# TensorE schedule of the fast path: layer 0 and layer 1 aggregation over more PSUM banks, and an early start on the first layer 3 chunk

A Trainium2 kernel in raw Bass, reviewed for correctness before it was run.

## The reference

~~~python
import numpy as np
import jax
import jax.numpy as jnp
def _softmax(x, axis=-1):
    return jax.nn.softmax(x, axis=axis)
def _gelu(x):
    return jax.nn.gelu(x, approximate=True)
def _silu(x):
    return jax.nn.silu(x)
def _sigmoid(x):
    return jax.nn.sigmoid(x)
def _layernorm(x, axis=-1, eps=1e-05):
    m = jnp.mean(x, axis=axis, keepdims=True)
    v = jnp.var(x, axis=axis, keepdims=True)
    return (x - m) / jnp.sqrt(v + eps)
def _scatter_add(tgt, idx, src, axis=0):
    return tgt.at[idx].add(src)
def _segment_sum(src, seg, n):
    return jax.ops.segment_sum(src, seg, n)
kernel_name = 'mk_adj_resnorm_d4_adj_r2_83c81e'
def setup_inputs(seed: int=0):
    np.random.seed(seed)
    _w = jnp.asarray
    def _rec_inputs():
        import jax
        import jax.numpy as jnp
        _gk = jax.random.key(seed)
        x = -0.0005207 + 1.001 * jax.random.normal(jax.random.fold_in(_gk, 1), (4096, 128), jnp.float32)
        _a = jax.random.bernoulli(jax.random.fold_in(_gk, 2), 0.00390625, (4096, 4096))
        _a = jnp.logical_or(_a, jnp.swapaxes(_a, -1, -2))
        _af = _a.astype(jnp.float32)
        adj = _af
        return (x, adj)
    x, adj = _rec_inputs()
    def _L0_gnn_setup():
        import jax, jax.numpy as jnp
        import numpy as np
        N = 4096
        IN = 128
        OUT = 128
        EDGE_P = 0.004
        key = jax.random.key(seed)
        k1, k2, k3, k4 = jax.random.split(key, 4)
        node_feats = jax.random.normal(k1, (N, IN), dtype=jnp.float32)
        a = (jax.random.uniform(k2, (N, N)) < EDGE_P).astype(jnp.float32)
        adj_matrix = jnp.maximum(a, a.T)
        W = jax.random.normal(k3, (OUT, IN), dtype=jnp.float32) / np.float32(np.sqrt(IN))
        b = jax.random.normal(k4, (OUT,), dtype=jnp.float32) * 0.01
        return {'node_feats': node_feats, 'adj_matrix': adj_matrix, 'W': W, 'b': b}
    _L0_gnn_all = _L0_gnn_setup()
    _L0_gnn_in = {k: v for k, v in _L0_gnn_all.items() if k in ('W', 'b')}
    del _L0_gnn_all
    def _L1_gnn_setup():
        import jax, jax.numpy as jnp
        import numpy as np
        N = 4096
        D = 128
        DENSITY = 0.02
        key = jax.random.key(seed)
        k1, k2, k3, k4 = jax.random.split(key, 4)
        inputs = jax.random.normal(k1, (N, D), dtype=jnp.float32)
        vals = jax.random.uniform(k2, (N, N), dtype=jnp.float32, minval=0.1, maxval=1.0)
        mask = jax.random.uniform(k3, (N, N), dtype=jnp.float32) < DENSITY
        adj = jnp.where(mask, vals, 0.0)
        H_v = 0.1 * jax.random.normal(k4, (D, 1), dtype=jnp.float32)
        return {'inputs': inputs, 'adj': adj, 'H_v': H_v}
    _L1_gnn_all = _L1_gnn_setup()
    _L1_gnn_in = {k: v for k, v in _L1_gnn_all.items() if k in ('H_v',)}
    del _L1_gnn_all
    def _L2_gnn_setup():
        import jax, jax.numpy as jnp
        import numpy as np
        N = 4096
        D = 128
        CUTOFF = 1.0
        MU = 1.0
        SIGMA = 0.5
        def sensitivity(r, mu, sigma):
            return jnp.exp(-(1.0 / r - 1.0 / mu) ** 2 / (2.0 * sigma * sigma))
        key = jax.random.key(seed)
        k_z, k_d, k_w = jax.random.split(key, 3)
        z = jax.random.normal(k_z, (N, D), dtype=jnp.float32)
        dist_matrix = jax.random.uniform(k_d, (N, N), dtype=jnp.float32) * 2.0 + 0.05
        W = jax.random.normal(k_w, (D, D), dtype=jnp.float32)
        B = jnp.zeros((D,), dtype=jnp.float32)
        return {'z': z, 'dist_matrix': dist_matrix, 'W': W, 'B': B}
    _L2_gnn_all = _L2_gnn_setup()
    _L2_gnn_in = {k: v for k, v in _L2_gnn_all.items() if k in ('W', 'B')}
    del _L2_gnn_all
    def _L3_gnn_setup():
        import jax, jax.numpy as jnp
        import numpy as np
        from jax import lax
        D_MODEL = 128
        D_STATE = 16
        D_CONV = 4
        EXPAND = 2
        D_INNER = EXPAND * D_MODEL
        DT_RANK = (D_MODEL + 15) // 16
        N = 2048
        EPS = 1e-05
        def _mamba(h, w_in, conv_w, conv_b, w_xp, w_dt, b_dt, A_log, D_skip, w_out):
            L = h.shape[0]
            xz = h @ w_in
            xc, z = (xz[:, :D_INNER], xz[:, D_INNER:])
            xpad = jnp.pad(xc, ((D_CONV - 1, 0), (0, 0)))
            xconv = sum((xpad[k:k + L] * conv_w[:, k] for k in range(D_CONV))) + conv_b
            u = jax.nn.silu(xconv)
            dbc = u @ w_xp
            dt = jax.nn.softplus(dbc[:, :DT_RANK] @ w_dt + b_dt)
            B = dbc[:, DT_RANK:DT_RANK + D_STATE]
            C = dbc[:, DT_RANK + D_STATE:]
            A = -jnp.exp(A_log)
            dA = jnp.exp(dt[:, :, None] * A[None])
            dBu = dt[:, :, None] * B[:, None, :] * u[:, :, None]
            def step(hst, inp):
                dAt, dBut, Ct = inp
                hst = dAt * hst + dBut
                return (hst, hst @ Ct)
            _, ys = lax.scan(step, jnp.zeros((D_INNER, D_STATE), h.dtype), (dA, dBu, C))
            y = ys + u * D_skip
            y = y * jax.nn.silu(z)
            return y @ w_out
        key = jax.random.key(seed)
        ks = jax.random.split(key, 16)
        x = jax.random.normal(ks[0], (N, D_MODEL), dtype=jnp.float32)
        a = jax.random.uniform(ks[1], (N, N), dtype=jnp.float32)
        adj = a / a.sum(axis=1, keepdims=True)
        s = lambda fi, fo: 1.0 / np.sqrt(fi)
        gcn_w = jax.random.uniform(ks[2], (D_MODEL, D_MODEL), jnp.float32, -s(D_MODEL, 0), s(D_MODEL, 0))
        gcn_b = jnp.zeros((D_MODEL,), jnp.float32)
        ln_g = jnp.ones((D_MODEL,), jnp.float32)
        ln_b = jnp.zeros((D_MODEL,), jnp.float32)
        w_in = jax.random.normal(ks[3], (D_MODEL, 2 * D_INNER), jnp.float32) * s(D_MODEL, 0)
        conv_w = jax.random.normal(ks[4], (D_INNER, D_CONV), jnp.float32) * s(D_CONV, 0)
        conv_b = jnp.zeros((D_INNER,), jnp.float32)
        w_xp = jax.random.normal(ks[5], (D_INNER, DT_RANK + 2 * D_STATE), jnp.float32) * s(D_INNER, 0)
        w_dt = jax.random.normal(ks[6], (DT_RANK, D_INNER), jnp.float32) * s(DT_RANK, 0)
        b_dt = jnp.log(jnp.expm1(jnp.exp(jax.random.uniform(ks[7], (D_INNER,), jnp.float32, np.log(0.001), np.log(0.1)))))
        A_log = jnp.log(jnp.broadcast_to(jnp.arange(1, D_STATE + 1, dtype=jnp.float32), (D_INNER, D_STATE)))
        D_skip = jnp.ones((D_INNER,), jnp.float32)
        w_out = jax.random.normal(ks[8], (D_INNER, D_MODEL), jnp.float32) * s(D_INNER, 0)
        return dict(x=x, adj=adj, gcn_w=gcn_w, gcn_b=gcn_b, ln_g=ln_g, ln_b=ln_b, w_in=w_in, conv_w=conv_w, conv_b=conv_b, w_xp=w_xp, w_dt=w_dt, b_dt=b_dt, A_log=A_log, D_skip=D_skip, w_out=w_out)
    _L3_gnn_all = _L3_gnn_setup()
    _L3_gnn_in = {k: v for k, v in _L3_gnn_all.items() if k in ('gcn_w', 'gcn_b', 'ln_g', 'ln_b', 'w_in', 'conv_w', 'conv_b', 'w_xp', 'w_dt', 'b_dt', 'A_log', 'D_skip', 'w_out')}
    del _L3_gnn_all
    return {'x': x, 'adj': adj, 'L0_gnn_W': _L0_gnn_in['W'], 'L0_gnn_b': _L0_gnn_in['b'], 'L1_gnn_H_v': _L1_gnn_in['H_v'], 'L2_gnn_W': _L2_gnn_in['W'], 'L2_gnn_B': _L2_gnn_in['B'], 'L3_gnn_gcn_w': _L3_gnn_in['gcn_w'], 'L3_gnn_gcn_b': _L3_gnn_in['gcn_b'], 'L3_gnn_ln_g': _L3_gnn_in['ln_g'], 'L3_gnn_ln_b': _L3_gnn_in['ln_b'], 'L3_gnn_w_in': _L3_gnn_in['w_in'], 'L3_gnn_conv_w': _L3_gnn_in['conv_w'], 'L3_gnn_conv_b': _L3_gnn_in['conv_b'], 'L3_gnn_w_xp': _L3_gnn_in['w_xp'], 'L3_gnn_w_dt': _L3_gnn_in['w_dt'], 'L3_gnn_b_dt': _L3_gnn_in['b_dt'], 'L3_gnn_A_log': _L3_gnn_in['A_log'], 'L3_gnn_D_skip': _L3_gnn_in['D_skip'], 'L3_gnn_w_out': _L3_gnn_in['w_out']}
def reference(x, adj, L0_gnn_W, L0_gnn_b, L1_gnn_H_v, L2_gnn_W, L2_gnn_B, L3_gnn_gcn_w, L3_gnn_gcn_b, L3_gnn_ln_g, L3_gnn_ln_b, L3_gnn_w_in, L3_gnn_conv_w, L3_gnn_conv_b, L3_gnn_w_xp, L3_gnn_w_dt, L3_gnn_b_dt, L3_gnn_A_log, L3_gnn_D_skip, L3_gnn_w_out):
    import jax
    import jax.numpy as jnp
    def _L0_gnn_ref(node_feats, adj_matrix, W, b):
        import jax, jax.numpy as jnp
        import numpy as np
        N = 4096
        IN = 128
        OUT = 128
        EDGE_P = 0.004
        n = adj_matrix.shape[0]
        adj = adj_matrix + jnp.eye(n, dtype=adj_matrix.dtype)
        deg = jnp.sum(adj, axis=1)
        dinv = jnp.where(deg > 0, deg ** (-0.5), 0.0)
        adj_norm = dinv[:, None] * adj * dinv[None, :]
        x = node_feats @ W.T + b
        mean = jnp.mean(x, axis=0, keepdims=True)
        std = jnp.std(x, axis=0, ddof=1, keepdims=True)
        x = (x - mean) / (std + 1e-06)
        return adj_norm @ x
    def _L1_gnn_ref(inputs, adj, H_v):
        import jax, jax.numpy as jnp
        import numpy as np
        N = 4096
        D = 128
        DENSITY = 0.02
        scores = jnp.squeeze(inputs @ H_v, -1)
        mask = adj != 0.0
        logits = adj * scores[None, :]
        neg = jnp.asarray(jnp.finfo(logits.dtype).min, logits.dtype)
        logits = jnp.where(mask, logits, neg)
        m = jnp.max(logits, axis=1, keepdims=True)
        e = jnp.where(mask, jnp.exp(logits - m), 0.0)
        s = jnp.sum(e, axis=1, keepdims=True)
        weights = e / jnp.where(s > 0, s, 1.0)
        return weights @ inputs
    def _L2_gnn_ref(z, dist_matrix, W, B):
        import jax, jax.numpy as jnp
        import numpy as np
        N = 4096
        D = 128
        CUTOFF = 1.0
        MU = 1.0
        SIGMA = 0.5
        def sensitivity(r, mu, sigma):
            return jnp.exp(-(1.0 / r - 1.0 / mu) ** 2 / (2.0 * sigma * sigma))
        msg = z @ W + B
        sens = sensitivity(dist_matrix, MU, SIGMA)
        weights = jnp.where(dist_matrix < CUTOFF, sens, 0.0)
        return weights @ msg
    def _L3_gnn_ref(x, adj, gcn_w, gcn_b, ln_g, ln_b, w_in, conv_w, conv_b, w_xp, w_dt, b_dt, A_log, D_skip, w_out):
        import jax, jax.numpy as jnp
        import numpy as np
        from jax import lax
        D_MODEL = 128
        D_STATE = 16
        D_CONV = 4
        EXPAND = 2
        D_INNER = EXPAND * D_MODEL
        DT_RANK = (D_MODEL + 15) // 16
        N = 2048
        EPS = 1e-05
        def _mamba(h, w_in, conv_w, conv_b, w_xp, w_dt, b_dt, A_log, D_skip, w_out):
            L = h.shape[0]
            xz = h @ w_in
            xc, z = (xz[:, :D_INNER], xz[:, D_INNER:])
            xpad = jnp.pad(xc, ((D_CONV - 1, 0), (0, 0)))
            xconv = sum((xpad[k:k + L] * conv_w[:, k] for k in range(D_CONV))) + conv_b
            u = jax.nn.silu(xconv)
            dbc = u @ w_xp
            dt = jax.nn.softplus(dbc[:, :DT_RANK] @ w_dt + b_dt)
            B = dbc[:, DT_RANK:DT_RANK + D_STATE]
            C = dbc[:, DT_RANK + D_STATE:]
            A = -jnp.exp(A_log)
            dA = jnp.exp(dt[:, :, None] * A[None])
            dBu = dt[:, :, None] * B[:, None, :] * u[:, :, None]
            def step(hst, inp):
                dAt, dBut, Ct = inp
                hst = dAt * hst + dBut
                return (hst, hst @ Ct)
            _, ys = lax.scan(step, jnp.zeros((D_INNER, D_STATE), h.dtype), (dA, dBu, C))
            y = ys + u * D_skip
            y = y * jax.nn.silu(z)
            return y @ w_out
        h = jax.nn.relu(adj @ x @ gcn_w + gcn_b)
        mu = h.mean(-1, keepdims=True)
        var = h.var(-1, keepdims=True)
        h = (h - mu) * lax.rsqrt(var + EPS) * ln_g + ln_b
        return _mamba(h, w_in, conv_w, conv_b, w_xp, w_dt, b_dt, A_log, D_skip, w_out)
    x = _layernorm(x + _L0_gnn_ref(x, adj, L0_gnn_W, L0_gnn_b), axis=-1)
    x = _layernorm(x + _L1_gnn_ref(x, adj, L1_gnn_H_v), axis=-1)
    x = _layernorm(x + _L2_gnn_ref(x, adj, L2_gnn_W, L2_gnn_B), axis=-1)
    x = _layernorm(x + _L3_gnn_ref(x, adj, L3_gnn_gcn_w, L3_gnn_gcn_b, L3_gnn_ln_g, L3_gnn_ln_b, L3_gnn_w_in, L3_gnn_conv_w, L3_gnn_conv_b, L3_gnn_w_xp, L3_gnn_w_dt, L3_gnn_b_dt, L3_gnn_A_log, L3_gnn_D_skip, L3_gnn_w_out), axis=-1)
    return x
_drawn_inputs = setup_inputs
def setup_inputs(seed=0):
    import zlib
    import numpy as np
    out = dict(_drawn_inputs(seed))
    spreads = {'L2_gnn_B': (0.0, 0.1),
     'L3_gnn_gcn_b': (0.0, 0.34),
     'L3_gnn_ln_g': (1.0, 0.2),
     'L3_gnn_ln_b': (0.0, 0.1),
     'L3_gnn_conv_b': (0.0, 0.1),
     'L3_gnn_D_skip': (1.0, 0.2)}
    factors = {'L0_gnn_b': 8.0}
    for name, (base, spread) in spreads.items():
        noise = np.random.default_rng([zlib.crc32(name.encode()), seed]).standard_normal(out[name].shape)
        drawn = base * np.exp(spread * noise) if base else spread * noise
        out[name] = jnp.asarray(drawn.astype(out[name].dtype))
    for name, factor in factors.items():
        out[name] = (out[name] * factor).astype(out[name].dtype)
    return out
~~~

## The kernel before

This version passed the check below.

Parts that the change does not touch are left out, as marked.

~~~python
from contextlib import ExitStack
import concourse.bass as bass
from concourse import mybir
ALU = mybir.AluOpType
ACT = mybir.ActivationFunctionType
AX_X = mybir.AxisListType.X
F32 = mybir.dt.float32
BF16 = mybir.dt.bfloat16
FP8 = mybir.dt.float8e4
P = 128
N = 4096
D = 128
T = N // P
CH = 512
NC = N // CH
DI = 2 * D
NH = DI // P
S = 16
R = 8
K = 4
EPS = 1e-5
FMAX = 3.4028234663852886e38
ZW = 3 * D + 4
PW = 1024
NP = N // PW
NPIECES = T * NP
BLK = PW // P
S_RANGE = 60.0
AT_SLOTS = 4
# ... lines 30 to 44 left out
def build(nc, x, adj, W0, b0, Hv, W2, B2, gcn_w, gcn_b, ln_g, ln_b, w_in, conv_w, conv_b, w_xp,
          w_dt, b_dt, A_log, D_skip, w_out, out):
    with ExitStack() as ctx:
        def sb(name, shape, dt=F32):
            return ctx.enter_context(nc.sbuf_tensor(name, shape, dt))
        def sem(name):
            return ctx.enter_context(nc.semaphore(name))
        bank = [ctx.enter_context(nc.psum_tensor(f"bank{i}", [P, CH], F32)) for i in range(8)]
# ... lines 53 to 194 left out
        LOADS = [
# ... lines 196 to 209 left out
        ALL_IN = 16 * len(LOADS)
# ... lines 211 to 215 left out
        with nc.Block() as block:
            @block.sync
            def _(sp):
                for dst, src in LOADS:
                    sp.dma_start(dst, src, allow_slow_non_contiguous=True).then_inc(s_in, 16)
                for p in range(NPIECES):
                    k = p % len(slots)
# ... lines 223 to 256 left out
            def _(pe):
# ... lines 258 to 267 left out
                for c in range(NC):
# ... lines 269 to 271 left out
                    nc.tensor.matmul(bank[2 + c % 2][:, :], w0T[:, :], x_scr[:, c * CH:(c + 1) * CH],
                                     start=True, stop=True).then_inc(lin_ps, 1)
                pe.wait_ge(lin_sb, NC)
                def degrees(p):
# ... lines 276 to 283 left out
                for p in range(NPIECES):
# ... lines 285 to 287 left out
                    for b in range(BLK):
                        last = nc.tensor.transpose(bank[p % 4][:, :].bitcast(BF16)[:, b * P:(b + 1) * P],
                                                   q01[:, p % 2, b * P:(b + 1) * P], ident_bf[:, :])
                    last.then_inc(q_tp, 1)
                    if p >= 3:
# ... lines 293 to 295 left out
                pe.wait_ge(mis_col, 1)
                nc.tensor.matmul(bank[7][0:1, 0:1], cs[:, 3:4], half[:, :], start=True, stop=True).then_inc(mis_tot, 1)
            @block.scalar
            def _(act):
# ... lines 300 to 307 left out
                for p in range(NPIECES):
                    act.wait_ge(q_tp, p + 1)
                    nc.scalar.copy(big[:, p * PW:(p + 1) * PW], bank[p % 4][:, :].bitcast(BF16), saturate=False)\
                        .then_inc(at_rdy, 1)
                    if p >= 2 and on_pool(p - 2):
                        a = slots[(p - 2) % len(slots)]
                        act.wait_ge(dif_rdy, pool_pieces.index(p - 2) + 1)
# ... lines 315 to 317 left out
            def _(dve):
# ... lines 319 to 361 left out
                dve.wait_ge(dif_sum, len(pool_pieces))
                nc.vector.tensor_reduce(cs[:, 3:4], miss[:, :], AX_X, ALU.add).then_inc(mis_col, 1)
                dve.wait_ge(mis_tot, 1)
                seq(nc.vector.tensor_scalar(flag[0:1, 0:1], bank[7][0:1, 0:1], 0.0, None, ALU.is_equal))
# ... lines 366 to 369 left out
            return ap.rearrange("p (q d) -> p q d", d=D)
        fast_count = []
        def fast_layer0():
            with nc.Block() as block:
                tmp = [[z2f[:, N + (2 * i + k) * CH:N + (2 * i + k + 1) * CH] for k in range(2)] for i in range(2)]
                @block.gpsimd
                def _(pool):
                    pool.wait_ge(f_dvar, 1)
                    nc.gpsimd.tensor_tensor(st_b[:, :], st_a[:, :], neg_half[:, :], ALU.pow).then_inc(f_dinv, 1)
                    for k in range(NC):
                        pool.wait_ge(f_var, k + 1)
                        nc.gpsimd.tensor_tensor(st_b[:, 4 * k:4 * k + 4], st_a[:, 4 * k:4 * k + 4],
                                                neg_half[:, 0:4], ALU.pow).then_inc(f_rstd, 1)
                    pool.wait_ge(f_rng, 1)
                    nc.gpsimd.partition_all_reduce(srange[:, 2:4], srange[:, 0:2], P,
                                                   bass.bass_isa.ReduceOp.max).then_inc(f_all, 1)
                @block.tensor
                def _(pe):
                    for g in range(NC):
                        if g >= 2:
                            pe.wait_ge(f_res, 2 * (g - 2) + 1)
                        for q in range(4):
                            last = nc.tensor.transpose(bank[g % 2][:, q * P:(q + 1) * P],
                                                       lin[:, (4 * g + q) * P:(4 * g + q + 1) * P], ident[:, :])
                        last.then_inc(f_tp, 1)
                    for r in range(T):
                        b = bank[2 + r % 4]
                        if r >= 4:
                            pe.wait_ge(f_rd, r - 3)
                        for jb in range(T):
                            if r == 0 and jb % 4 == 0:
                                pe.wait_ge(f_z, jb // 4 + 1)
                            nc.tensor.matmul(b[:, 0:3 * D], at8[:, r, jb, :], z1[:, jb, 0:3 * D],
                                             start=(jb == 0), stop=False)
                        nc.tensor.matmul(b[:, 0:3 * D], ident_bf[:, :], z1[:, r, 0:3 * D], start=False, stop=True)\
                            .then_inc(f_mm, 1)
                @block.scalar
                def _(act):
                    for g in range(NC):
                        for part in range(2):
                            act.wait_ge(f_res, 2 * g + 1 + part)
                            nc.scalar.copy(z1[:, 4 * g:4 * g + 4, part * D:(part + 1) * D],
                                           v4(tmp[g % 2][part])).then_inc(f_hi, 1)
                @block.vector
                def _(dve):
                    seq = Chain(dve, fast_seq)
                    seq(nc.vector.tensor_scalar(st_a[:, :], deg[:, :], 1e-37, None, ALU.max))
                    nc.vector.tensor_copy(st_a[:, :], st_a[:, :]).then_inc(f_dvar, 1)
                    dve.wait_ge(f_dinv, 1)
                    seq(nc.vector.scalar_tensor_tensor(out=dinv[:, :], in0=deg[:, :], scalar=0.0, in1=st_b[:, :],
                                                       op0=ALU.is_gt, op1=ALU.mult))
                    for g in range(NC + 1):
                        if g < NC:
                            dve.wait_ge(f_tp, g + 1)
                            if g >= 2:
                                dve.wait_ge(f_z, g - 1)
                            nc.vector.tensor_tensor(v4(tmp[g % 2][0]), v4(bank[g % 2][:, :]),
                                                    bc(dinv[:, 4 * g:4 * g + 4], 4), ALU.mult).then_inc(f_res, 1)
                            dve.wait_ge(f_hi, 2 * g + 1)
                            nc.vector.tensor_tensor(v4(tmp[g % 2][1]), v4(tmp[g % 2][0]),
                                                    z1[:, 4 * g:4 * g + 4, 0:D], ALU.subtract).then_inc(f_res, 1)
                        if g >= 1:
                            k = g - 1
                            dve.wait_ge(f_hi, 2 * k + 2)
                            nc.vector.tensor_tensor(z1[:, 4 * k:4 * k + 4, 2 * D:3 * D], v4(tmp[k % 2][1]),
                                                    z1[:, 4 * k:4 * k + 4, D:2 * D], ALU.subtract).then_inc(f_z, 1)
                    v = [qf[:, i * D:(i + 1) * D] for i in range(2)]
                    def norm(k):
                        dve.wait_ge(f_rstd, k + 1)
                        for q in range(4):
                            r = 4 * k + q
                            nc.vector.tensor_scalar(xs[:, r, :], xs[:, r, :], mvs[:, q, 0:1], st_b[:, r:r + 1],
                                                    ALU.subtract, ALU.mult).then_inc(fast_seq, 1)
                            seq.n += 1
                        dve.wait_ge(fast_seq, seq.base + seq.n)
                        for q in range(4):
                            r = 4 * k + q
                            nc.vector.tensor_tensor_reduce(qf[:, 2 * D:3 * D], xs[:, r, :], hv_bc[:, :], 1.0, 0.0,
                                                           ALU.mult, ALU.add, srow[:, r:r + 1]).then_inc(fast_seq, 1)
                            seq.n += 1
                            dve.wait_ge(fast_seq, seq.base + seq.n)
                    for r in range(T):
                        dve.wait_ge(f_mm, r + 1)
                        seq(nc.vector.tensor_reduce(v[r % 2], bank[2 + r % 4][:, 0:3 * D]
                                                    .rearrange("p (k d) -> p d k", k=3), AX_X, ALU.add))
                        nc.vector.scalar_tensor_tensor(out=xs[:, r, :], in0=v[r % 2], scalar=dinv[:, r:r + 1],
                                                       in1=xs[:, r, :], op0=ALU.mult, op1=ALU.add).then_inc(f_rd, 1)
                        dve.wait_ge(f_rd, r + 1)
                        if r % 4 == 0 and r:
                            norm(r // 4 - 1)
                        seq(nc.vector.bn_stats(bn[:, r % 4, :], xs[:, r, :]))
                        seq(nc.vector.bn_aggr(mvs[:, r % 4, :], bn[:, r % 4, :]))
                        if r % 4 == 3:
                            nc.vector.tensor_scalar(st_a[:, r - 3:r + 1], mvs[:, :, 1], EPS, None, ALU.add)\
                                .then_inc(f_var, 1)
                    norm(NC - 1)
                    seq(nc.vector.tensor_reduce(srange[:, 0:1], srow[:, :], AX_X, ALU.max))
                    seq(nc.vector.tensor_reduce(srange[:, 1:2], srow[:, :], AX_X, ALU.min))
                    nc.vector.tensor_scalar(srange[:, 1:2], srange[:, 1:2], -1.0, None, ALU.mult).then_inc(f_rng, 1)
                    dve.wait_ge(f_all, 1)
                    seq(nc.vector.tensor_tensor(cs[0:1, 1:2], srange[0:1, 2:3], srange[0:1, 3:4], ALU.add))
                    seq(nc.vector.tensor_scalar(flag[0:1, 1:2], cs[0:1, 1:2], S_RANGE, None, ALU.is_le))
                    seq(nc.vector.tensor_scalar(srange[:, 0:1], srange[:, 2:3], -1.0, None, ALU.mult))
                    fast_count.append(seq.n)
        def fast_rest():
            with nc.Block() as block:
                tmp = [[z1f[:, (2 * i + k) * CH:(2 * i + k + 1) * CH] for k in range(2)] for i in range(2)]
                wt = st_a
                @block.gpsimd
                def _(pool):
                    for k in range(2 * NC):
                        pool.wait_ge(g_var, k + 1)
                        nc.gpsimd.tensor_tensor(den1[:, :], mvs[:, :, 1], neg_half[:, 0:4], ALU.pow).then_inc(g_rstd, 1)
                @block.tensor
                def _(pe):
                    for r in range(T):
                        b = bank[r % 4]
                        if r >= 4:
                            pe.wait_ge(g_rd, r - 3)
                        for jb in range(T):
                            if r == 0 and jb % 4 == 0:
                                pe.wait_ge(e_z, jb // 4 + 1)
                            last = nc.tensor.matmul(b[:, 0:ZW - 1], at8[:, r, jb, :], z2[:, jb, 0:ZW - 1],
                                                    start=(jb == 0), stop=(jb == T - 1))
                        last.then_inc(g_mm, 1)
                @block.scalar
                def _(act):
                    nc.scalar.activation(wt[:, :], srow[:, :], ACT.Exp, bias=srange[:, 0:1]).then_inc(f_w, 1)
                    for g in range(NC):
                        for part in range(2):
                            act.wait_ge(e_res, 2 * g + 1 + part)
                            nc.scalar.copy(z2[:, 4 * g:4 * g + 4, part * D:(part + 1) * D],
                                           v4(tmp[g % 2][part])).then_inc(e_hi, 1)
                @block.vector
                def _(dve):
                    seq = Chain(dve, fast_seq)
                    seq.total = seq.base = fast_count[0]
                    dve.wait_ge(f_w, 1)
                    w0, w1 = 3 * D, 3 * D + 1
                    wr = qf[:, 0:T]
                    seq(nc.vector.tensor_copy(z2[:, :, w0], wt[:, :]))
                    seq(nc.vector.tensor_tensor(wr, wt[:, :], z2[:, :, w0], ALU.subtract))
                    seq(nc.vector.tensor_copy(z2[:, :, w1], wr))
                    seq(nc.vector.tensor_tensor(z2[:, :, w1 + 1], wr, z2[:, :, w1], ALU.subtract))
                    for g in range(NC + 1):
                        if g < NC:
                            if g >= 2:
                                dve.wait_ge(e_z, g - 1)
                            nc.vector.tensor_tensor(v4(tmp[g % 2][0]), xs[:, 4 * g:4 * g + 4, :],
                                                    bc(wt[:, 4 * g:4 * g + 4], 4), ALU.mult).then_inc(e_res, 1)
                            dve.wait_ge(e_hi, 2 * g + 1)
                            nc.vector.tensor_tensor(v4(tmp[g % 2][1]), v4(tmp[g % 2][0]),
                                                    z2[:, 4 * g:4 * g + 4, 0:D], ALU.subtract).then_inc(e_res, 1)
                        if g >= 1:
                            k = g - 1
                            dve.wait_ge(e_hi, 2 * k + 2)
                            nc.vector.tensor_tensor(z2[:, 4 * k:4 * k + 4, 2 * D:3 * D], v4(tmp[k % 2][1]),
                                                    z2[:, 4 * k:4 * k + 4, D:2 * D], ALU.subtract).then_inc(e_z, 1)
                    dve.wait_ge(e_z, NC)
                    v = qf[:, 0:D]
                    dd = cs
                    stats = [0]
                    def stat(q, r):
                        seq(nc.vector.bn_stats(bn[:, q, :], xs[:, r, :]))
                        seq(nc.vector.bn_aggr(mvs[:, q, :], bn[:, q, :]))
                    def spread():
                        nc.vector.tensor_scalar(mvs[:, :, 1], mvs[:, :, 1], EPS, None, ALU.add).then_inc(g_var, 1)
                        stats[0] += 1
                        dve.wait_ge(g_rstd, stats[0])
                    def norm(q, r):
                        seq(nc.vector.tensor_scalar(xs[:, r, :], xs[:, r, :], mvs[:, q, 0:1], den1[:, q:q + 1],
                                                    ALU.subtract, ALU.mult))
                    for k in range(NC):
                        for q in range(4):
                            r = 4 * k + q
                            dve.wait_ge(g_mm, r + 1)
                            seq(nc.vector.tensor_reduce(v, bank[r % 4][:, 0:3 * D]
                                                        .rearrange("p (k d) -> p d k", k=3), AX_X, ALU.add))
                            nc.vector.tensor_reduce(dd[:, 0:1], bank[r % 4][:, 3 * D:3 * D + 3], AX_X, ALU.add)\
                                .then_inc(g_rd, 1)
                            dve.wait_ge(g_rd, r + 1)
                            seq(nc.vector.tensor_scalar(dd[:, 1:2], dd[:, 0:1], 0.0, None, ALU.is_le))
                            seq(nc.vector.tensor_tensor(dd[:, 2:3], dd[:, 0:1], dd[:, 1:2], ALU.add))
                            seq(nc.vector.reciprocal(dd[:, 3:4], dd[:, 2:3]))
                            seq(nc.vector.scalar_tensor_tensor(out=xs[:, r, :], in0=v, scalar=dd[:, 3:4],
                                                               in1=xs[:, r, :], op0=ALU.mult, op1=ALU.add))
                            stat(q, r)
                        spread()
                        for q in range(4):
                            norm(q, 4 * k + q)
                        for q in range(4):
                            stat(q, 4 * k + q)
                        spread()
                        for q in range(4):
                            r = 4 * k + q
                            norm(q, r)
                            res = qf[:, D:2 * D]
                            seq(nc.vector.tensor_copy(z1[:, r, 0:D], xs[:, r, :]))
                            seq(nc.vector.tensor_tensor(res, xs[:, r, :], z1[:, r, 0:D], ALU.subtract))
                            seq(nc.vector.tensor_copy(z1[:, r, D:2 * D], res))
                            nc.vector.tensor_tensor(z1[:, r, 2 * D:3 * D], res, z1[:, r, D:2 * D], ALU.subtract)\
                                .then_inc(g_z, 1)
                            dve.wait_ge(g_z, r + 1)
        def general_start(G, count):
            with nc.Block() as block:
# ... lines 575 to 597 left out
                def _(dve):
# ... lines 599 to 602 left out
                    with dve.Fori(0, T // 2) as i:
                        for par in range(2):
                            dve.wait_ge(G["a_loaded"][par], i * 16 + 16)
                            nc.vector.tensor_reduce(deg[:, bass.ds(i * 2 + par, 1)], a_row[par], AX_X, ALU.add)\
                                .then_inc(G["deg_used"], 1)
                    dve.wait_ge(G["deg_used"], T)
                    seq(nc.vector.tensor_scalar(deg[:, :], deg[:, :], 1.0, None, ALU.add))
                    nc.vector.tensor_scalar(st_a[:, :], deg[:, :], 1e-37, None, ALU.max).then_inc(G["var_rdy"], 1)
                    dve.wait_ge(G["pow_rdy"], 1)
                    seq(nc.vector.scalar_tensor_tensor(out=dinv[:, :], in0=deg[:, :], scalar=0.0, in1=st_b[:, :],
# ... lines 613 to 616 left out
        def a_pass(G, count, turn, kind, rhs):
# ... lines 618 to 621 left out
            def tiles(eng, body):
                for r in range(2):
                    body(r, r, True)
                with eng.Fori(1, T // 2) as i:
                    for par in range(2):
                        body(i * 2 + par, par, False)
            with nc.Block() as block:
                @block.sync
# ... lines 630 to 643 left out
                def _(pe):
                    def tile(r, par, first):
                        t = r + base
                        def products(g):
                            pe.wait_ge(G["at_ready"], t * 8 + (g + 1))
                            if g == 0 and not (first and base == 0):
                                pe.wait_ge(G["y_read"], t + (-1))
                            for q in range(4):
                                jb = 4 * g + q
                                last = nc.tensor.matmul(bank[2 + par][:, 0:D],
                                                        at_sb[:, g % AT_SLOTS, q * P:(q + 1) * P], rhs[:, jb, :],
# ... lines 655 to 840 left out
        def mamba(m, fused):
            def pool_n(c):
                return POOL_C if fused and c >= 1 else ()
            def before(c, n, on_pool):
# ... lines 845 to 850 left out
                return total
            def at_(c, per, k):
                return c * per + k
            def own(c):
# ... lines 855 to 868 left out
            def before_in(c, n, where):
                k, j = c, n - 1
                while j >= 0 or (fused and k > 0):
                    if j < 0:
                        k, j = k - 1, S - 1
# ... lines 874 to 877 left out
            def summing(c, turn):
                n = turn - 1
                return [k for k in (n, n - 2) if 0 <= k < S and (k in pool_n(c)) == (k < n)]
            def summed(c, n):
                if not fused:
# ... lines 883 to 885 left out
            def pe_prep(pe, c, step):
                o = own(c)
                if step == 1:
                    pe.wait_ge(m["ax_sb"], c + 1)
                    if fused and c:
                        pe.wait_ge(m["hT_sb"], c)
                    for q in range(4):
                        nc.tensor.matmul(bank[6][:, q * P:(q + 1) * P], o["ax"][:, q * P:(q + 1) * P], gw[:, :],
                                         start=True, stop=False)
                        last = nc.tensor.matmul(bank[6][:, q * P:(q + 1) * P], ones_f[0:1, :], gbbc[0:1, :],
                                                start=False, stop=True)
                    last.then_inc(m["h_ps"], 1)
                elif step == 2:
# ... lines 899 to 903 left out
                elif step in (3, 4):
                    if step == 3:
                        pe.wait_ge(m["hT_sb"], c + 1)
                        if fused and c:
                            pe.wait_ge(m["sp_abs"], c * 2 * NH)
                    for i, b in enumerate((5, 7)):
                        k = 2 * (step - 3) + i
                        if step == 4:
                            pe.wait_ge(m["xz_sb"], at_(c, 4, i + 1))
                        nc.tensor.matmul(bank[b][:, :], win[:, k * P:(k + 1) * P], hT, start=True, stop=True)\
                            .then_inc(m["xz_ps"], 1)
                elif step == 5:
# ... lines 916 to 920 left out
                else:
                    pe.wait_ge(m["dtr_rdy"], c + 1)
                    pe.wait_ge(m["bc_rdy"], c + 1)
                    for h, b in enumerate((5, 7)):
                        nc.tensor.matmul(bank[b][:, :], wdt[:, h * P:(h + 1) * P], o["dtr"], start=True, stop=True)\
                            .then_inc(m["dt_ps"], 1)
            def b_bank(c, n):
                return (2, 6)[n % 2] if fused and c >= 1 else 2
            def c_bank(c, n):
                return (7, 3, 4)[((c - 2) * S + n) % 3] if fused and c >= 2 else 3 + n % 2
            def pe_b(pe, c, n):
                if n == 0:
# ... lines 933 to 935 left out
                nc.tensor.matmul(bank[b_bank(c, n)][:, :], sel[:, n:n + 1].broadcast_to([96, P]), own(c)["bc3"],
                                 start=True, stop=True).then_inc(m["b_ps"], 1)
            def pe_c(pe, c, n):
                if last := before_in(c, n, c_bank):
                    k, j = last
                    if j in pool_n(k):
                        pe.wait_ge(m["cs_rdy"], before(k, j, True) // NH + 1)
                    else:
                        pe.wait_ge(m["prod_v"], before(k, j, False) + NH)
                nc.tensor.matmul(bank[c_bank(c, n)][:, :], sel[:, S + n:S + n + 1].broadcast_to([96, P]),
                                 own(c)["bc3"], start=True, stop=True).then_inc(m["c_ps"], 1)
            def pe_sum(pe, c, n):
                if n == 0 and fused and c:
                    pe.wait_ge(m["yz_rdy"], c * NH)
                for h in range(NH):
                    if n in pool_n(c):
                        pe.wait_ge(m["prod_p"], before(c, n, True) + (h + 1))
                    else:
                        pe.wait_ge(m["prod_v"], before(c, n, False) + (h + 1))
                    nc.tensor.matmul(bank[h][:, :], ident[:, :], slot(c, h, n), start=(n == 0),
                                     stop=(n == S - 1)).then_inc(m["summed"], 1)
            def pe_out(pe, c):
                pe.wait_ge(m["yz_rdy"], at_(c, NH, NH))
                for q in range(4):
                    for h in range(NH):
                        last = nc.tensor.matmul(bank[5][:, q * P:(q + 1) * P], yz[h][:, q * P:(q + 1) * P],
                                                wout[:, h, :], start=(h == 0), stop=(h == NH - 1))
                last.then_inc(m["o_ps"], 1)
            def l3_bank(k):
                return bank[k % 2]
            def pe_l3(pe, k, lo, hi):
                if lo == 0 and k >= 2:
                    pe.wait_ge(m["ax_sb"], k - 1)
                for i in range(lo, hi):
                    jb, part = i // 3, i % 3
                    last = nc.tensor.matmul(l3_bank(k)[:, :], z1[:, jb, part * D:(part + 1) * D],
                                            at8[:, 4 * k:4 * k + 4, jb, :], start=(i == 0), stop=(i == 3 * T - 1))
                if hi == 3 * T:
                    last.then_inc(m["ax_ps"], 1)
            def act_prep(act, c, step):
                o = own(c)
                if step == 0:
                    act.wait_ge(m["ax_ps"], c + 1)
                    nc.scalar.copy(o["ax"], l3_bank(c)[:, :]).then_inc(m["ax_sb"], 1)
                elif step == 1:
                    act.wait_ge(m["h_ps"], c + 1)
                    nc.scalar.activation(hbuf, bank[6][:, :], ACT.Relu).then_inc(m["h_rdy"], 1)
                elif step == 2:
                    act.wait_ge(m["hT_ps"], c + 1)
                    nc.scalar.activation(hT, bank[6][:, :], ACT.Identity, bias=lnb[:, :], scale=lng[:, :])\
                        .then_inc(m["hT_sb"], 1)
                elif step == 3:
                    act.wait_ge(m["carried"], at_(c, NH, NH))
                    for k, b in enumerate((5, 7)):
                        act.wait_ge(m["xz_ps"], at_(c, 4, k + 1))
                        nc.scalar.copy(xcp[k][:, K - 1:], bank[b][:, :]).then_inc(m["xz_sb"], 1)
                elif step == 4:
# ... lines 993 to 1002 left out
                else:
                    if fused and c:
                        act.wait_ge(m["dt_rdy"], c * NH)
                    for h, b in enumerate((5, 7)):
# ... lines 1007 to 1017 left out
            def act_main(act, c, n):
                o = own(c)
                if n == 0:
                    act.wait_ge(m["dt_rdy"], at_(c, NH, NH))
                    if fused and c == 0:
                        act.wait_ge(m["ax_ps"], NC)
                act.wait_ge(m["b_ps"], at_(c, S, n + 1))
                if n >= 2:
                    act.wait_ge(m["dBu_rdy"], at_(c, NH * S, (n - 1) * NH))
                elif fused and c:
                    act.wait_ge(m["dBu_rdy"], c * NH * S + (n - 1) * NH)
                nc.scalar.copy(b_sb[n % 2], bank[b_bank(c, n)][:, :]).then_inc(m["b_rdy"], 1)
                if n - 1 in pool_n(c):
                    act.wait_ge(m["c_ps"], at_(c, S, n))
                    j = before(c, n - 1, True) // NH
                    if j >= 2:
                        act.wait_ge(m["prod_p"], (j - 1) * NH)
                    nc.scalar.copy(c_sb[j % 2], bank[c_bank(c, n - 1)][:, :]).then_inc(m["cs_rdy"], 1)
                for h in range(NH):
                    if n >= 2:
                        act.wait_ge(m["scanned"], at_(c, NH * S, (n - 2) * NH + h + 1))
                    elif fused and c:
                        act.wait_ge(m["scanned"], c * NH * S + (n - 2) * NH + h + 1)
                    nc.scalar.activation(dA[h][n % 2], o["dt"][h], ACT.Exp, scale=Aneg[:, h, n:n + 1])\
                        .then_inc(m["dA_rdy"], 1)
            def pool_prep(pool, c, step):
# ... lines 1044 to 1048 left out
                else:
                    if fused and c == 0:
                        pool.wait_ge(m["ax_ps"], NC)
                    for h in range(NH):
                        pool.wait_ge(m["dt_rdy"], at_(c, NH, h + 1))
                        if fused and c >= 2 and h:
                            pool.wait_ge(m["dBu_rdy"], (c - 1) * NH * S)
                        nc.gpsimd.tensor_tensor(o["dtu"][h], o["dt"][h], o["u"][h], ALU.mult).then_inc(m["dtu_rdy"], 1)
            def pool_c(pool, c, n):
                j = before(c, n, True) // NH
                pool.wait_ge(m["cs_rdy"], j + 1)
                for h in range(NH):
# ... lines 1061 to 1063 left out
            def pool_main(pool, c, n):
# ... lines 1065 to 1068 left out
                for h in range(NH):
                    if last := before_in(c, n, place):
                        pool.wait_ge(m["summed"], summed(*last) + (h + 1))
                    nc.gpsimd.tensor_tensor(slot(c, h, n), o["dtu"][h], b_sb[n % 2], ALU.mult)\
                        .then_inc(m["dBu_rdy"], 1)
                if n >= 2 and n - 2 in pool_n(c):
                    pool_c(pool, c, n - 2)
            def pool_out(pool, c):
# ... lines 1077 to 1186 left out
            with nc.Block() as block:
# ... lines 1188 to 1204 left out
                def _(pe):
                    if not fused:
                        with pe.Fori(0, NC) as c:
                            for step in range(1, 7):
                                pe_prep(pe, c, step)
                            pe_b(pe, c, 0)
                            pe_c(pe, c, 0)
                            for n in range(S):
                                if n + 1 < S:
                                    pe_b(pe, c, n + 1)
                                if n >= 1:
                                    pe_sum(pe, c, n - 1)
                                if n + 1 < S:
                                    pe_c(pe, c, n + 1)
                            pe_sum(pe, c, S - 1)
                            pe_out(pe, c)
                        return
                    for t in range(TURNS):
                        per = 3 * T // PER
                        pe_l3(pe, t // PER, t % PER * per, t % PER * per + per)
                        for k, step in tasks("PE", t - TURNS):
                            pe_prep(pe, k, step)
                    pe_b(pe, 0, 0)
                    pe_b(pe, 0, 1)
                    pe_c(pe, 0, 0)
                    for t in range(NC * S):
                        c, n = t // S, t % S
                        if t + 2 < NC * S:
                            pe_b(pe, (t + 2) // S, (t + 2) % S)
                        if t + 1 < NC * S:
                            pe_c(pe, (t + 1) // S, (t + 1) % S)
                        if n == 0 and c:
                            for k in summing(c - 1, S):
                                pe_sum(pe, c - 1, k)
                        for k in summing(c, n):
                            pe_sum(pe, c, k)
                        if n == 2 and c:
                            pe_out(pe, c - 1)
                        for k, step in tasks("PE", t):
# ... lines 1244 to 1248 left out
                def _(act):
# ... lines 1250 to 1253 left out
                    if not fused:
                        with act.Fori(0, NC) as c:
                            act.wait_ge(m["osb_free"], c + 1)
                            nc.scalar.copy(own(c)["ax"], ax_all[:, bass.ds(c * CH, CH)]).then_inc(m["ax_sb"], 1)
                            for step in range(1, 8):
                                act_prep(act, c, step)
# ... lines 1260 to 1268 left out
                def _(pool):
# ... lines 1270 to 1277 left out
                    for t in range(-TURNS, NC * S):
                        c, n = t // S, t % S
                        if t >= 0:
                            pool_main(pool, c, n)
                            if n == 5 and c:
                                pool_out(pool, c - 1)
                            if n == 12 and c + 1 < NC:
                                pool_prep(pool, c + 1, 2)
                        for k, step in tasks("POOL", t):
# ... lines 1287 to 1291 left out
                def _(dve):
# ... lines 1293 to 1309 left out
                    for t in range(-TURNS, NC * S):
                        c, n = t // S, t % S
                        if t >= 0:
                            dve_main(dve, c, n)
                            if c and n == 0:
                                dve_gate(dve, seq, c - 1)
                            elif c and n in (3, 6):
                                dve_out(dve, seq, c - 1, n // 3)
                        for k, step in tasks("DVE", t):
# ... lines 1319 to 1322 left out
        PER = 6
        TURNS = PER * NC
        STEPS = {"PE": [(1, 1, 1), (2, 3, 5), (3, 4, 7), (4, 5, 8), (5, 7, 12), (6, 8, 14)],
# ... lines 1326 to 1328 left out
        AHEAD = {"PE": 1, "ACT": 2, "POOL": 1, "DVE": 0}
        POOL_C = (4, 8, 12)
# ... lines 1331 to 1372 left out
_INS = ['x', 'adj', 'L0_gnn_W', 'L0_gnn_b', 'L1_gnn_H_v', 'L2_gnn_W', 'L2_gnn_B', 'L3_gnn_gcn_w', 'L3_gnn_gcn_b',
        'L3_gnn_ln_g', 'L3_gnn_ln_b', 'L3_gnn_w_in', 'L3_gnn_conv_w', 'L3_gnn_conv_b', 'L3_gnn_w_xp', 'L3_gnn_w_dt',
        'L3_gnn_b_dt', 'L3_gnn_A_log', 'L3_gnn_D_skip', 'L3_gnn_w_out']
_OUTS = [((N, D), 'float32')]
def kernel(**inputs):
# ... lines 1378 to 1383 left out
    for name in _INS:
        a = _np.ascontiguousarray(inputs[name])
        arrays[f"in_{name}_dram"] = a
        args.append(nc.dram_tensor(f"in_{name}_dram", a.shape, _mybir.dt.from_np(a.dtype), kind="ExternalInput").ap())
    for i, (shape, dtype) in enumerate(_OUTS):
        dt = _mybir.dt.from_np(_np.dtype(dtype))
        args.append(nc.dram_tensor(f"out_{i}_dram", shape, dt, kind="ExternalOutput").ap())
# ... lines 1391 to 1395 left out
~~~

## The change

The change keeps TensorE busy while VectorE and ScalarE are still splitting activations into bf16 parts. The first four row tiles of layers 0 and 1 accumulate side by side in four banks as each group of four source blocks arrives. Later tiles rotate over six banks in layer 0 and eight in layer 1. At the end of `fast_rest`, TensorE computes the first 84 of the 96 products of layer 3 chunk 0, and the fused mamba block finishes that accumulation.

~~~diff
--- before.py
+++ after.py
@@ -384,26 +384,37 @@
                     nc.gpsimd.partition_all_reduce(srange[:, 2:4], srange[:, 0:2], P,
                                                    bass.bass_isa.ReduceOp.max).then_inc(f_all, 1)
                 @block.tensor
                 def _(pe):
-                    for g in range(NC):
+                    def lin_back(g):
                         if g >= 2:
                             pe.wait_ge(f_res, 2 * (g - 2) + 1)
                         for q in range(4):
                             last = nc.tensor.transpose(bank[g % 2][:, q * P:(q + 1) * P],
                                                        lin[:, (4 * g + q) * P:(4 * g + q + 1) * P], ident[:, :])
                         last.then_inc(f_tp, 1)
-                    for r in range(T):
-                        b = bank[2 + r % 4]
-                        if r >= 4:
-                            pe.wait_ge(f_rd, r - 3)
-                        for jb in range(T):
-                            if r == 0 and jb % 4 == 0:
-                                pe.wait_ge(f_z, jb // 4 + 1)
-                            nc.tensor.matmul(b[:, 0:3 * D], at8[:, r, jb, :], z1[:, jb, 0:3 * D],
+                    def neighbours(r, jbs):
+                        for jb in jbs:
+                            nc.tensor.matmul(bank[2 + r % 6][:, 0:3 * D], at8[:, r, jb, :], z1[:, jb, 0:3 * D],
                                              start=(jb == 0), stop=False)
-                        nc.tensor.matmul(b[:, 0:3 * D], ident_bf[:, :], z1[:, r, 0:3 * D], start=False, stop=True)\
-                            .then_inc(f_mm, 1)
+                    def self_loop(r):
+                        nc.tensor.matmul(bank[2 + r % 6][:, 0:3 * D], ident_bf[:, :], z1[:, r, 0:3 * D],
+                                         start=False, stop=True).then_inc(f_mm, 1)
+                    lin_back(0)
+                    lin_back(1)
+                    for g in range(NC):
+                        if g + 2 < NC:
+                            lin_back(g + 2)
+                        pe.wait_ge(f_z, g + 1)
+                        for r in range(4):
+                            neighbours(r, range(4 * g, 4 * g + 4))
+                    for r in range(4):
+                        self_loop(r)
+                    for r in range(4, T):
+                        if r >= 6:
+                            pe.wait_ge(f_rd, r - 5)
+                        neighbours(r, range(T))
+                        self_loop(r)
                 @block.scalar
                 def _(act):
                     for g in range(NC):
                         for part in range(2):
@@ -449,9 +460,9 @@
                             seq.n += 1
                             dve.wait_ge(fast_seq, seq.base + seq.n)
                     for r in range(T):
                         dve.wait_ge(f_mm, r + 1)
-                        seq(nc.vector.tensor_reduce(v[r % 2], bank[2 + r % 4][:, 0:3 * D]
+                        seq(nc.vector.tensor_reduce(v[r % 2], bank[2 + r % 6][:, 0:3 * D]
                                                     .rearrange("p (k d) -> p d k", k=3), AX_X, ALU.add))
                         nc.vector.scalar_tensor_tensor(out=xs[:, r, :], in0=v[r % 2], scalar=dinv[:, r:r + 1],
                                                        in1=xs[:, r, :], op0=ALU.mult, op1=ALU.add).then_inc(f_rd, 1)
                         dve.wait_ge(f_rd, r + 1)
@@ -470,8 +481,17 @@
                     seq(nc.vector.tensor_tensor(cs[0:1, 1:2], srange[0:1, 2:3], srange[0:1, 3:4], ALU.add))
                     seq(nc.vector.tensor_scalar(flag[0:1, 1:2], cs[0:1, 1:2], S_RANGE, None, ALU.is_le))
                     seq(nc.vector.tensor_scalar(srange[:, 0:1], srange[:, 2:3], -1.0, None, ALU.mult))
                     fast_count.append(seq.n)
+        def l3_bank(k):
+            return bank[k % 2]
+        def pe_l3(k, lo, hi):
+            for i in range(lo, hi):
+                jb, part = i // 3, i % 3
+                last = nc.tensor.matmul(l3_bank(k)[:, :], z1[:, jb, part * D:(part + 1) * D],
+                                        at8[:, 4 * k:4 * k + 4, jb, :], start=(i == 0), stop=(i == 3 * T - 1))
+            return last
+        L3_EARLY = T - 4
         def fast_rest():
             with nc.Block() as block:
                 tmp = [[z1f[:, (2 * i + k) * CH:(2 * i + k + 1) * CH] for k in range(2)] for i in range(2)]
                 wt = st_a
@@ -481,18 +501,25 @@
                         pool.wait_ge(g_var, k + 1)
                         nc.gpsimd.tensor_tensor(den1[:, :], mvs[:, :, 1], neg_half[:, 0:4], ALU.pow).then_inc(g_rstd, 1)
                 @block.tensor
                 def _(pe):
-                    for r in range(T):
-                        b = bank[r % 4]
-                        if r >= 4:
-                            pe.wait_ge(g_rd, r - 3)
-                        for jb in range(T):
-                            if r == 0 and jb % 4 == 0:
-                                pe.wait_ge(e_z, jb // 4 + 1)
-                            last = nc.tensor.matmul(b[:, 0:ZW - 1], at8[:, r, jb, :], z2[:, jb, 0:ZW - 1],
+                    def neighbours(r, jbs):
+                        for jb in jbs:
+                            last = nc.tensor.matmul(bank[r % 8][:, 0:ZW - 1], at8[:, r, jb, :], z2[:, jb, 0:ZW - 1],
                                                     start=(jb == 0), stop=(jb == T - 1))
-                        last.then_inc(g_mm, 1)
+                        if jb == T - 1:
+                            last.then_inc(g_mm, 1)
+                    for g in range(NC):
+                        pe.wait_ge(e_z, g + 1)
+                        for r in range(4):
+                            neighbours(r, range(4 * g, 4 * g + 4))
+                    for r in range(4, T):
+                        if r >= 8:
+                            pe.wait_ge(g_rd, r - 7)
+                        neighbours(r, range(T))
+                    pe.wait_ge(g_z, L3_EARLY)
+                    pe.wait_ge(g_rd, T - 7)
+                    pe_l3(0, 0, 3 * L3_EARLY)
                 @block.scalar
                 def _(act):
                     nc.scalar.activation(wt[:, :], srow[:, :], ACT.Exp, bias=srange[:, 0:1]).then_inc(f_w, 1)
                     for g in range(NC):
@@ -542,11 +569,11 @@
                     for k in range(NC):
                         for q in range(4):
                             r = 4 * k + q
                             dve.wait_ge(g_mm, r + 1)
-                            seq(nc.vector.tensor_reduce(v, bank[r % 4][:, 0:3 * D]
+                            seq(nc.vector.tensor_reduce(v, bank[r % 8][:, 0:3 * D]
                                                         .rearrange("p (k d) -> p d k", k=3), AX_X, ALU.add))
-                            nc.vector.tensor_reduce(dd[:, 0:1], bank[r % 4][:, 3 * D:3 * D + 3], AX_X, ALU.add)\
+                            nc.vector.tensor_reduce(dd[:, 0:1], bank[r % 8][:, 3 * D:3 * D + 3], AX_X, ALU.add)\
                                 .then_inc(g_rd, 1)
                             dve.wait_ge(g_rd, r + 1)
                             seq(nc.vector.tensor_scalar(dd[:, 1:2], dd[:, 0:1], 0.0, None, ALU.is_le))
                             seq(nc.vector.tensor_tensor(dd[:, 2:3], dd[:, 0:1], dd[:, 1:2], ALU.add))
@@ -960,19 +987,8 @@
                     for h in range(NH):
                         last = nc.tensor.matmul(bank[5][:, q * P:(q + 1) * P], yz[h][:, q * P:(q + 1) * P],
                                                 wout[:, h, :], start=(h == 0), stop=(h == NH - 1))
                 last.then_inc(m["o_ps"], 1)
-            def l3_bank(k):
-                return bank[k % 2]
-            def pe_l3(pe, k, lo, hi):
-                if lo == 0 and k >= 2:
-                    pe.wait_ge(m["ax_sb"], k - 1)
-                for i in range(lo, hi):
-                    jb, part = i // 3, i % 3
-                    last = nc.tensor.matmul(l3_bank(k)[:, :], z1[:, jb, part * D:(part + 1) * D],
-                                            at8[:, 4 * k:4 * k + 4, jb, :], start=(i == 0), stop=(i == 3 * T - 1))
-                if hi == 3 * T:
-                    last.then_inc(m["ax_ps"], 1)
             def act_prep(act, c, step):
                 o = own(c)
                 if step == 0:
                     act.wait_ge(m["ax_ps"], c + 1)
@@ -1220,9 +1236,17 @@
                             pe_out(pe, c)
                         return
                     for t in range(TURNS):
                         per = 3 * T // PER
-                        pe_l3(pe, t // PER, t % PER * per, t % PER * per + per)
+                        k, lo = t // PER, t % PER * per
+                        if lo == 0 and k >= 2:
+                            pe.wait_ge(m["ax_sb"], k - 1)
+                        if k == 0:
+                            lo = max(lo, 3 * L3_EARLY)
+                        if lo < (t % PER + 1) * per:
+                            last = pe_l3(k, lo, (t % PER + 1) * per)
+                        if t % PER == PER - 1:
+                            last.then_inc(m["ax_ps"], 1)
                         for k, step in tasks("PE", t - TURNS):
                             pe_prep(pe, k, step)
                     pe_b(pe, 0, 0)
                     pe_b(pe, 0, 1)
~~~

## The check

The check is the build for the chip, then a run in the instruction-level simulator with its race detector on. The run must end, and the outputs must be finite and agree with the reference within bounds. The ways it can end:

A. it passes
B. a data race: two accesses to the same memory (SBUF, PSUM or DRAM) that nothing orders, a PSUM bank conflict among them
C. a semaphore race: a wait that different increments can meet, or an increment or clear that is not ordered with a wait and can change what the wait sees
D. deadlock or hang: instructions wait on each other for ever, whether the build finds the cycle, the simulator stops, or the run times out
E. NaN or inf turns up in an output or on the way
F. wrong values: finite, but they differ from the reference by more than the check allows
G. a read of memory that was never written or still holds another tile's data, or an access out of bounds
H. the build refuses the kernel: no space, an operand or instruction that the hardware rules do not allow, or a check of the builder such as low-precision accumulation
I. the chip stops the program with an error

## The review, before the run

**Layer 0, banks 0 and 1.** `lin_back(g)` transposes into `bank[g % 2]` and waits for `f_res >= 2*(g-2)+1`. VectorE raises `f_res` twice per group, and the first raise belongs to the instruction that reads the bank. The value 2(g-2)+1 therefore means that group g-2 has been read. Safe.

**Layer 0, deadlock.** In trip g, TensorE issues `lin_back(g + 2)` and then waits for `f_z >= g+1`. VectorE raises that count in its trip g+1, after `f_tp >= g+2`, which `lin_back(g+1)` supplied one trip earlier or in the prologue. `lin_back(g+2)` needs `f_res >= 2g+1`, which of TensorE's counts needs only `f_tp >= g+1`; the `f_hi` and `f_z` counts that VectorE waits for before it are older ones. At g = 7, VectorE's trip 8 has no first half and needs no further transpose. No cycle.

**Layer 0, banks 2 to 7.** Tiles 0 to 3 keep four groups open at once in banks 2 to 5. Each has one `start` at jb = 0 and one `stop` in `self_loop`. The PSUM page says a start clears bits only in its own 2 KiB bank, so neither the neighbouring groups nor the interleaved transposes disturb a partial sum.

Tiles 4 and 5 open banks 6 and 7. The earlier use of bank 7 was in the preceding block, where VectorE read it through a waited `seq`. Tile r >= 6 reuses the bank of r-6 after `f_rd >= r-5`, so tiles 0 to r-6 have been consumed. VectorE reads the matching `bank[2 + r % 6]`. `f_mm` still rises 32 times, in tile order.

**Layer 0, z1.** `f_z = g+1` covers all three parts of blocks 4g to 4g+3, since VectorE waits for `f_hi >= 2k+2` first. The self loops come after `f_z = 8`.

**Layer 1, banks.** Tiles 0 to 7 take banks 0 to 7. Tile r >= 8 waits for `g_rd >= r-7`, which means r-8 was read; both reductions now use `bank[r % 8]`, and the first is waited before the second raises `g_rd`. In `neighbours`, `jb` after the loop equals 31 only on the last group, so `g_mm` rises exactly once per tile. The 387 fp32 columns take 1548 bytes and fit a bank. The weight columns of z2 are written through `seq` before any `e_z`.

**Early layer 3.** `pe.wait_ge(g_z, L3_EARLY)` waits for 28, reached after VectorE finishes k = 6. By then TensorE has already issued every product that VectorE needs, so the wait ends. Blocks 0 to 27 of z1 are final, and VectorE writes only blocks 28 to 31 afterwards. The tmp buffers inside z1f were retired by `dve.wait_ge(e_z, NC)`.

Bank 0 last held tile 24, and `g_rd >= 25` covers its read. VectorE meanwhile reads banks 4 to 7 for tiles 28 to 31. No bank conflict.

**Across the block boundary.** This place deserves the least trust: bank 0 is left with an open accumulation, and no semaphore marks the end of the 84 products. In the fused loop `per` = 16. For k = 0, `lo` becomes 84, trips 0 to 4 issue nothing, and trip 5 runs products 84 to 95 with the only `stop`. Product 0 alone carries `start`, and each product runs once.

`ax_ps` rises on product 95, and matmuls complete in order, so ScalarE's copy of bank 0 follows all 96. TensorE's visible preparation steps use banks 5 to 7, and `pe_sum` into banks 0 and 1 comes after all layer 3 products. The old code already relied on the block boundary for z1. The visible guards on `ax_ps >= NC` protect later reuse of that storage. The remaining doubt is hidden code between the two blocks that might touch bank 0; nothing shown suggests it.

**Scope and numerics.** `l3_bank`, `pe_l3` and `L3_EARLY` now live in `build`, visible to both users. The `ax_sb` wait and `ax_ps` raise moved to the caller for every k. The reuse of `k` in the tasks loop is harmless, because it is reassigned each trip. Sum order within each tile is unchanged.

Chances: A 89%, B 4%, C 1%, D 2%, E 0.5%, F 2%, G 0.5%, H 0.5%, I 0.5%.
Forecast: A.

## The result

The version passed the check.

## Which parts matter

Each of these was run through the same check:

- the change without its part at lines 395 to 405 (from `for r in range(T):`) of the kernel before: deadlocked ("DeadlockException: Deadlock detected! / simulate(): machine quiescent with 68 timeline(s) still parked — deadlock: /   core 0 I-19780: parked on DeviceAcquire { device: Engine { engine: Pool, component: WAIT_STAGE }, role: OTHER, parts: DeviceParts { mask: 65535, mode: 0 } }")
- the change without its part at lines 485 to 494 (from `for r in range(T):`) of the kernel before: read memory that it had not written, or went out of bounds ("RuntimeError: Attempt to read data for psum tensor bank4 (id: 5) accessed memory that's uninitialized")

## Why

The version passed: the build was accepted, and the simulator with its race detector found no fault and outputs within bounds. What follows says which lines carry that. Apart from the two runs with a part left out, the slips named are not run.

**The lead of the transposes in layer 0.** In TensorE's trip g the order is `lin_back(g + 2)`, then `pe.wait_ge(f_z, g + 1)`. On VectorE, that value of `f_z` is raised in trip g+1, below `dve.wait_ge(f_tp, g + 1)`, which there asks for g+2 (for g = 7, trip 8 has no such wait). The calls `lin_back(0)` and `lin_back(1)` before the loop, and the lead of two inside it, supply that count before TensorE waits. Had trip g called only `lin_back(g)`, with no calls before the loop, TensorE would wait for `f_z` above the call that lets VectorE raise it, and both would stop.

The run without lines 395 to 405 shows that VectorE cannot go on without these transposes; it does not show how large the lead must be. Line 388 has become `def lin_back(g):`, and every call of it lies in the part left out. No transpose is issued and `f_tp` stays 0. VectorE stands at its first `f_tp` wait, above every raise of `f_z`, and TensorE stands at the old `pe.wait_ge(f_z, jb // 4 + 1)`. The one parked instruction that the message prints wants the Pool engine's wait stage; from the code, Pool probably stands at `pool.wait_ge(f_var, k + 1)`, whose raise lies further down VectorE's stream. That run therefore says nothing about six banks against four.

**Writer and reader must use one bank map.** In layer 1 both sides use `bank[r % 8]`. In the run without lines 485 to 494, TensorE rotated over four banks again while VectorE read eight. Tile 4 then went to bank 0 and VectorE read bank 4, as the message names. Layer 0 had written columns 0 to 383 of bank 4, so the columns from `3 * D` on, which the second reduction reads, are the likely unwritten ones; the message does not give columns.

**Reuse of banks.** Tile r takes over the bank of r-6 in layer 0 after `pe.wait_ge(f_rd, r - 5)`, and of r-8 in layer 1 after `pe.wait_ge(g_rd, r - 7)`. Both counts mean the older tile was read. One less would let TensorE overwrite a bank not yet read.

**Four open groups.** The groups stand in four different banks, each with one `start=(jb == 0)`. The Trainium skill's page on PSUM says a first matmul clears status bits only in its own bank and the quadrants it writes. Two groups in one bank could have lost partial sums.

**The accumulation split across blocks.** `L3_EARLY` is 28, so 84 products run early. They read z1 blocks 0 to 27, which `pe.wait_ge(g_z, L3_EARLY)` covers. In the fused loop, `lo = max(lo, 3 * L3_EARLY)` makes trips 0 to 4 issue nothing for k = 0, and trip 5 runs products 84 to 95. Starting at 80 would have added four products twice. `ax_ps` is raised after product 95.

**Not settled.** No run varied a single wait value, the split at 84 or the block boundary by itself; the second run also lacked the early products, but it stopped in layer 1, before they would have mattered. The left-out lines between the blocks are known good only through the pass.

## On a chip

No chip run is shown. The Trainium skill's page on PSUM supports that partial sums in separate banks, and the open one in bank 0, keep their status bits until a first matmul, or a transpose of 1- or 2-byte elements, next writes the same bank and quadrants. The actual gain from the overlap, and the rounding of the products on a chip, rest on nothing shown.

## The review in hindsight

The forecast was right. The deciding step was tracing TensorE and VectorE together in layer 0: trip g needs `f_tp >= g+2`, "which `lin_back(g+1)` supplied one trip earlier or in the prologue". The run without lines 395 to 405 deadlocked once those calls were gone, so the dependence of `f_z` on the transposes is real; the lead that the review counted was not varied.

It also matched the two bank maps on both sides: "VectorE reads the matching `bank[2 + r % 6]`" and "both reductions now use `bank[r % 8]`". The second run broke the layer 1 match and failed at bank 4.

The place it trusted least, bank 0 left open across the block boundary, was argued by counting products 84 to 95, with hidden code between the blocks left as a doubt. Neither partial run tested that place; the pass of the whole version covers it only as one result. No real flaw appears in the argument.

## What to carry to other kernels

When a loop of producer steps is turned into a helper that is called ahead of a wait, list every call and check that the count it supplies is reached before the waiting engine stops. When the number of rotating banks changes, change writer, reader and reuse wait together: the run with a four-bank writer and an eight-bank reader read uninitialized PSUM. When several accumulations stay open at once, give each its own bank, because a first matmul clears status bits over its whole bank in the quadrants it writes.
